# A change to a kernel

A Trainium2 kernel in raw Bass. Each change is traced through the code before it is run; then its result is given, and at the end why.

## The inputs

From the reference program:

~~~python
kernel_name = 'mk_flamingo_gated_d2_seqx_r4_8d3de0'
~~~

The reference program's inputs, by name, type and shape:

~~~text
x: float32 [16, 256, 256]
ctx_1024: float32 [16, 256, 256]
g_xattn: float32 [2]
g_ffn: float32 [2]
L0_xattn_Wq: float32 [256, 256]
L0_xattn_Wk: float32 [256, 256]
L0_xattn_Wv: float32 [256, 256]
L0_ffn_gate_w: float32 [32, 256]
L0_ffn_e_bias: float32 [32]
L0_ffn_up_w: float32 [32, 128, 256]
L0_ffn_down_w: float32 [32, 256, 128]
L0_ffn_shared_up_w: float32 [512, 256]
L0_ffn_shared_down_w: float32 [256, 512]
L1_xattn_wq: float32 [256, 256]
L1_xattn_bq: float32 [256]
L1_xattn_wk: float32 [256, 256]
L1_xattn_bk: float32 [256]
L1_xattn_wv: float32 [256, 256]
L1_xattn_bv: float32 [256]
L1_xattn_wo: float32 [256, 256]
L1_xattn_bo: float32 [256]
L1_ffn_W_fc: float32 [1024, 256]
L1_ffn_W_proj: float32 [256, 1024]
~~~

## The kernel

This version passes the check below. Parts that the changes do not touch are left out, as marked.

~~~python
from contextlib import ExitStack
import numpy as np
import concourse.bass as bass
from concourse import mybir
F32 = mybir.dt.float32
F16 = mybir.dt.float16
I32 = mybir.dt.int32
ALU = mybir.AluOpType
ACT = mybir.ActivationFunctionType
AX_X = mybir.AxisListType.X
P = 128
NB, SEQ, D = 16, 256, 256
# ... lines 13 to 17 left out
EXPERTS, SHARED = 32, 4
# ... lines 19 to 39 left out
    at = 0
# ... lines 41 to 64 left out
        self.sem = sem
        self.events = list(events)
    def at(self, g, event):
        return HEAD + g * len(self.events) + self.events.index(event) + 1
def wait(eng, sem, value):
    if not isinstance(value, int) or value > 0:
        eng.wait_ge(sem, value)
class Banks:
    def __init__(self, banks, full, read, steps):
        self.banks, self.full, self.read, self.steps = banks, full, read, list(steps)
# ... lines 75 to 83 left out
    def wait_free(self, eng, g, step):
        wait(eng, self.reader(step), self.read_at(g, step, 0))
# ... lines 86 to 89 left out
class Ring:
# ... lines 91 to 97 left out
    def wait_free(self, eng, step):
        wait(eng, self.reader(step), self.place[step] // len(self.banks))
# ... lines 100 to 103 left out
class Events:
    def __init__(self, sem, each=1):
        self.sem, self.each = sem, each
    def at(self, n, k=0):
        return n * self.each + k + 1
# ... lines 109 to 111 left out
def spike_thresholds():
    one = np.float32
    def spikes(drive):
        mem, n = one(0), 0
        for _ in range(STEPS):
            reset = one(mem - one(THRESHOLD) > 0)
            mem = one(BETA) * mem + drive - reset * one(THRESHOLD)
# ... lines 119 to 121 left out
    for n in range(1, STEPS + 1):
        none, some = 0, int(np.float32(2 * STEPS * THRESHOLD).view(np.int32))
        while some - none > 1:
            half = (none + some) // 2
            if spikes(np.int32(half).view(np.float32)) >= n:
# ... lines 127 to 160 left out
def build(nc, x, ctx, gates, weights0, weights_r, weights1, consts, ebias, bqk, bv, x_mid, ct_mid, xs, ys, den_mid, out):
    with ExitStack() as whole:
        sem = lambda name: whole.enter_context(nc.semaphore(name))
        psum = [whole.enter_context(nc.psum_tensor(f"bank{b}", [P, 512], F32)) for b in range(8)]
        def sb(name, shape, dt=F32, to=whole):
            return to.enter_context(nc.sbuf_tensor(name, shape, dt))
# ... lines 167 to 199 left out
        before = sb("before", [P, GROUPS + 1, EXPERTS], F16, layer0)
# ... lines 201 to 212 left out
        counted, tabled, tab_full, tab_in = (sem(f"t_{n}") for n in ("counted", "tabled", "tab_full", "tab_in"))
# ... lines 214 to 268 left out
        with ExitStack() as first:
# ... lines 270 to 313 left out
            NORM_AT, ROW_AT, F_AT, ROUTE_AT = 52, 61, 61, (69, 72, 75, 78, 81)
            LOGITS_AT = F_AT + 5
# ... lines 316 to 318 left out
            acc = psum[0:2]
# ... lines 320 to 337 left out
            down_done = Signal(sem("a_down_done"), range(SHARED))
# ... lines 339 to 354 left out
            def _(sp):
                def load_x(g):
                    wait(sp, x_out[g % 4], 16 * (g // 4))
# ... lines 358 to 367 left out
                load_x(0)
                load_x(1)
# ... lines 370 to 372 left out
                for g in range(GROUPS):
# ... lines 374 to 379 left out
                    if g + 2 < GROUPS:
                        load_x(g + 2)
# ... lines 382 to 390 left out
            def steps_pe(pe, g):
# ... lines 392 to 464 left out
                def down(f):
# ... lines 466 to 468 left out
                    for tt in range(TT):
                        mm = pe.matmul(acc[tt // 2][:, (tt % 2) * D:(tt % 2 + 1) * D], hid[:, f % NH, tt * P:(tt + 1) * P],
                                       weight0("down", f * D, D), start=f == 0 and tt % 2 == 0, stop=f == SHARED - 1,
                                       skip_group_check=True)
                    mm.then_inc(down_done.sem, 1)
                def rank():
                    pe.wait_ge(masked.sem, masked.at(g, 0))
                    wait(pe, tallied, g)
# ... lines 477 to 486 left out
                return ([(K_AT, project, "k", m, ctx_t) for m in range(2)]
# ... lines 488 to 492 left out
                        + [(F_AT + dt, turn_f, dt) for dt in range(DT)] + [(LOGITS_AT, logits)]
# ... lines 494 to 497 left out
            def _(pe):
# ... lines 499 to 502 left out
                wait(pe, tallied, GROUPS)
                pe.matmul(tab_bank[:, 0:EXPERTS], ones16[:, :], before[:, GROUPS, :], start=True, stop=True) \
                  .then_inc(counted, 1)
# ... lines 506 to 511 left out
            def steps_act(act, g):
                def high_ctx():
# ... lines 514 to 516 left out
                    nc.scalar.activation(ct_hi, ctx_t[:, :, :], ACT.Copy, scale=SX).then_inc(ctx_high.sem, 1)
                def turned_x(dt):
# ... lines 519 to 521 left out
                    nc.scalar.activation(xt[:, dt, :], ringf.bank(f"x{dt}")[:, :], ACT.Copy) \
                      .then_inc(ringf.reader(f"x{dt}"), 1)
                def values(n):
# ... lines 525 to 527 left out
                    nc.scalar.activation(val[:, 2 * n:2 * n + 2, :].rearrange("p t d -> p (t d)"),
                                         ringf.bank(f"v{n}")[:, :], ACT.Copy) \
# ... lines 530 to 542 left out
                def high_row():
                    act.wait_ge(normed[1].sem, normed[1].at(g, 0))
                    wait(act, sent[g % 3], SENT * (g // 3))
                    nc.scalar.activation(x_row[g % 3][:, :, 0, :], xn[1][:, :, :], ACT.Copy, scale=SX) \
                      .then_inc(row_high.sem, 1)
                def turned_f(dt):
# ... lines 549 to 551 left out
                    nc.scalar.activation(xf[:, dt, :], ringm.bank(f"f{dt}")[:, :], ACT.Copy) \
# ... lines 553 to 559 left out
                def rectify(f):
                    ringu.wait_full(act, g, f"up{f}")
                    act.wait_ge(down_done.sem, down_done.at(g, f) - NH)
# ... lines 563 to 567 left out
                return ([(0, high_ctx), (7, normalise, 0)]
                        + [(X_AT + 3, turned_x, dt) for dt in range(DT)]
                        + [(V_AT + 2 + 2 * n, values, n) for n in range(2)]
                        + [(ROW_AT - 1, normalise, 1), (ROW_AT, high_row),
                           (F_AT + 2, turned_f, 0), (F_AT + 3, turned_f, 1), (LOGITS_AT + 2, exponent)]
# ... lines 573 to 575 left out
            def _(act):
                def high_routed(e):
                    act.wait_ge(routed_in, 16 * (EXPERTS // AT_ONCE))
                    wait(act, routed_split, e)
                    nc.scalar.activation(routed_half(e, 0), raw(e), ACT.Copy, scale=SW).then_inc(routed_high, 1)
# ... lines 581 to 590 left out
            def steps_dve(dve, g):
# ... lines 592 to 721 left out
                def add_shared(n):
                    dve.wait_ge(down_done.sem, down_done.at(g, SHARED - 1))
                    rows = xs_tok[:, 2 * n:2 * n + 2, :].rearrange("p t d -> p (t d)")
                    V.scalar_tensor_tensor(out=rows, in0=acc[n][:, :], scalar=tanh_g[:, 1:2], in1=rows,
# ... lines 726 to 737 left out
            def _(dve):
# ... lines 739 to 746 left out
                def count_tiles():
                    for t in tiles:
                        V.memset(t[:, 0:16], 0.0)
                    dve.wait_ge(counted, 1)
# ... lines 751 to 813 left out
            def _(pool):
                for s in (*var_done, *rsqrt, *shifted, *normed, ctx_high, ctx_low, turned, summed, row_high, row_low, scored, masked,
                          slotted, weighed, hid_done, down_done, x_done):
# ... lines 817 to 820 left out
        with ExitStack() as second:
            y_slot = sb("y_slot", [P, GROUPS * TT, EXPERTS], to=second)
            y_top = sb("y_top", [P, GROUPS * TT, 8], to=second)
            y_at, y_in_step = (sb(n, [P, GROUPS * TT, TOP_K], I32, second) for n in ("y_at", "y_in_step"))
            NR, NX, NH, NY, NO = 3, 3, 3, 4, 8
            rows = [sb(f"row_tile{b}", [P, 2, 2, ROW_COLS], to=second) for b in range(NR)]
            NS = 6
            row_share = sb("row_share", [P, NS, 2, 2], to=second)
            xt = [sb(f"xt_tile{b}", [P, 2, 2 * DT, 2 * TILE], F16, second) for b in range(NX)]
            relu = sb("relu_tile", [P, 2, 4 * TILE], to=second)
            hid = sb("hid_tile", [P, 2, 4 * TILE], to=second)
            hid_hi, hid_lo = (sb(f"hid_tile_{n}", [P, NH, 4 * TILE], F16, second) for n in ("hi", "lo"))
            y = sb("y_tile", [P, NO, 2, D], to=second)
            stage1 = [sb(f"stage1_{n}", [P, STAGE[1]], to=second) for n in range(2)]
# ... lines 835 to 846 left out
            block = second.enter_context(nc.Block())
# ... lines 848 to 852 left out
            def _(sp):
# ... lines 854 to 865 left out
                for n in range(PAIRS + 6):
                    if n < PAIRS:
                        if 4 * n % BATCH_TILES == 0:
                            row_of += entries(sp, 0, 4 * n // BATCH_TILES, sets, EXPERTS * ROOM - TILE)
                        wait(sp, rows_full[1], n - NR + 1)
                        wait(sp, shared_out, n - NR + 1)
# ... lines 872 to 886 left out
            def _(pe):
# ... lines 888 to 890 left out
                def turn_rows(n):
                    pe.wait_ge(rows_loaded[n % NR], 64 * (n // NR + 1))
                    for j in range(2):
                        wait(pe, rows_turned[j], n)
# ... lines 895 to 900 left out
                def up(n):
                    for j in range(2):
                        pe.wait_ge(rows_turned[j], n + 1)
                    wait(pe, relu_done, n - 1)
# ... lines 905 to 910 left out
                def down(n):
                    pe.wait_ge(hid_lo_done, n + 1)
                    for j in range(2):
                        tile = 2 * n + j
                        wait(pe, y_done[tile % 2], (tile - NY) // 2 + 1)
# ... lines 916 to 934 left out
            def _(act):
                n1 = STAGE[1]
                def turned_rows(n):
                    act.wait_ge(rows_full[0], n + 1)
                    wait(act, up_full, n - NX + 1)
                    nc.scalar.activation(xt[n % NX][:, 0, :, :].rearrange("p c t -> p (c t)"),
                                         turn_bank[0][:, :].bitcast(F16), ACT.Copy).then_inc(rows_turned[0], 1)
                turned_rows(0)
                for n in range(PAIRS + LAG):
                    if n + 1 < PAIRS:
                        turned_rows(n + 1)
                    if n < PAIRS:
                        act.wait_ge(up_full, n + 1)
                        wait(act, hid_done, n - 1)
                        nc.scalar.activation(relu[:, n % 2, :], up_bank[n % 2][:, :], ACT.Relu, scale=1 / (SX * SW)) \
                          .then_inc(relu_done, 1)
                    if 1 <= n <= PAIRS:
                        m = n - 1
                        act.wait_ge(hid_done, m + 1)
                        wait(act, down_full, 2 * (m - NH + 1))
                        nc.scalar.activation(hid_hi[:, m % NH, :], hid[:, m % 2, :], ACT.Copy).then_inc(hid_hi_done, 1)
                    if n >= LAG:
                        tile = 2 * (n - LAG)
                        act.wait_ge(down_full, tile + 1)
                        wait(act, stored[tile // 2 % len(stored)], 16 * (tile // NO))
                        act.wait_ge(shared_out, tile // 2 + 1)
                        for h in range(2):
                            ins = nc.scalar.activation(y[:, tile % NO, h, :], y_bank[tile % NY][:, h * D:(h + 1) * D], ACT.Copy,
                                                       scale=row_share[:, tile // 2 % NS, 0, h:h + 1])
                        ins.then_inc(y_done[0], 1)
                    if n % 8 == 5 and n // 8 < PIECES1:
                        i = n // 8
                        act.wait_ge(loaded1[i % 2], i // 2 * 16 + 16)
                        nc.scalar.activation(w1_hi[:, i * n1:(i + 1) * n1], stage1[i % 2][:, :], ACT.Copy, scale=SW) \
                          .then_inc(rounded1, 1)
            @block.vector
            def _(dve):
# ... lines 972 to 997 left out
                def turned_rows(n):
                    dve.wait_ge(rows_full[1], n + 1)
                    wait(dve, up_full, n - NX + 1)
# ... lines 1001 to 1003 left out
                for n in range(PAIRS + LAG):
                    if n + 1 < PAIRS:
                        turned_rows(n + 1)
                    if n < PAIRS:
                        dve.wait_ge(relu_done, n + 1)
                        wait(dve, hid_hi_done, n - 1)
                        wait(dve, hid_lo_done, n - 1)
# ... lines 1011 to 1016 left out
                    if n >= LAG:
                        tile = 2 * (n - LAG) + 1
                        dve.wait_ge(down_full, tile + 1)
                        wait(dve, stored[tile // 2 % len(stored)], 16 * (tile // NO))
# ... lines 1021 to 1034 left out
            def _(pool):
# ... lines 1036 to 1038 left out
                for n in range(PAIRS):
                    if 4 * n % BATCH_TILES == 0:
                        expert_of += entries(pool, 2, 4 * n // BATCH_TILES, sets, EXPERTS - 1)
                    pool.wait_ge(rows_loaded[n % NR], 64 * (n // NR + 1))
                    for j in range(2):
                        wait(pool, y_done[j], n - NS + 1)
                    for s in range(4):
                        ins = nc.gpsimd.tensor_copy(row_share[:, n % NS, s // 2, s % 2:s % 2 + 1],
                                                    rows[n % NR][:, s // 2, s % 2, bass.ds(expert_of[4 * n + s] + D, 1)])
                    ins.then_inc(shared_out, 1)
        layer0.close()
        with ExitStack() as second:
            NXT, NST, NPR, BATCH = 6, 3, 8, 4
            NQ = NB
            x_tok = [sb(f"x1_tok{r}", [P, TT, D], to=second) for r in range(NXT)]
            xn = sb("xn1", [P, TT, D], to=second)
            xn_f = sb("xn1_f", [P, PAIR, D], to=second)
            stats, stats_x = (sb(f"stats1{n}", [P, TT, 6], to=second) for n in ("", "_x"))
            moments, moments_f = (sb(f"moments1{n}", [P, TT, 2], to=second) for n in ("", "_f"))
            var_eps, rstd = (sb(f"{n}1", [P, TT], to=second) for n in ("var_eps", "rstd"))
            var_eps_f, rstd_f = (sb(f"{n}1_f", [P, PAIR], to=second) for n in ("var_eps", "rstd"))
            xt_hi, xt_lo = (sb(f"xt1_{n}", [P, DT, T], F16, second) for n in ("hi", "lo"))
            ct = [sb(f"ct1{p}", [P, 2, DT, T], F16, second) for p in range(2)]
            qk = sb("qk", [P, 2, T], to=second)
            qk_hi, qk_lo = ([sb(f"qk_{n}{p}", [P, 4, T], F16, second) for p in range(2)] for n in ("hi", "lo"))
            v_one = [sb(f"v_one{p}", [P, TT, HEADS, 2 * HD], to=second) for p in range(2)]
            ROLES = 3 * HD
            q_stack, k_stack = ([sb(f"{n}_stack{r}", [P, HEADS // 2, SEQ], F16, second) for r in range(NST)] for n in "qk")
            row_max = [sb(f"row_max{b}", [P, 2, 2, HEADS // 2], to=second) for b in range(PAIR)]
            max_hi, max_lo = (sb(f"max_{n}", [HEADS, SEQ], F16, second) for n in ("hi", "lo"))
            prob = sb("prob", [P, NPR, 2, SEQ], to=second)
            mixed = [sb(f"mixed{b}", [P, 2, 2 * SEQ], to=second) for b in range(PAIR)]
            den = sb("den_rows", [P, 4 * 4 * SEQ // P], to=second)
            den_inv = sb("den_inv", [P, 4 * 4 * SEQ // P], to=second)
            inverse = sb("inverse", [P, 2, 2 * SEQ], to=second)
            att = sb("att", [P, 2, 4, SEQ], F16, second)
            att_hi, att_lo = (att[:, n, :, :] for n in range(2))
            xf_hi, xf_lo = (sb(f"xf1_{n}", [P, DT, SEQ], F16, second) for n in ("hi", "lo"))
# ... lines 1077 to 1083 stand in the diff
            ROW = 16
            TURN = PAIR * ROW
            NORM_X = 11
            FRONT = {"k0": 4, "k1": 7, "x0": 19, "x1": 21, "q0": 23, "q1": 25, "v0": 27, "v1": 29}
            FRONT0 = {"k0": 1, "k1": 3, "xs0": 12, "qs0": 14, "v0": 16, "v1": 18, "xs1": 30, "qs1": 33}
            norm_at = lambda g: NORM_X + 3 if g == 1 else NORM_X
            MAX_AT = TURN
            TURN_AT = MAX_AT + ROW
            EXP_AT = TURN_AT + 7
            MIXED = EXP_AT + ROW + 2
            DIVIDE = MIXED + 9
            WO_AT = DIVIDE + 5
# ... lines 1096 to 1103 stand in the diff
            firsts = Ring(psum[2:4], sem("c_first_full"), [sem(f"c_first_read{b}") for b in range(2)],
                          [(n, h) for n in range(NQ) for h in heads])
            seconds = Ring(psum[4:6], sem("c_second_full"), [sem(f"c_second_read{b}") for b in range(2)],
                           [(n, h) for n in range(NQ) for h in heads])
            front = Ring(psum[6:7], sem("c_front_full"), [sem("c_front_read")],
                         by_slot([(TURN * g + at, (g, s)) for g in range(GROUPS) for s, at in (FRONT if g else FRONT0).items()]
                                 + [(ROW * n + TURN_AT, (n, "turn")) for n in range(NQ)]))
            tail = Ring(psum[7:8], sem("c_tail_full"), [sem("c_tail_read")],
                        by_slot([(ROW * n + at, (n, s)) for n in range(NQ)
                                 for s, at in [("wo", WO_AT), ("f", F_AT)]
                                 + [(f"up{i}", UP_AT + 2 * i) for i in range(UPS)]]))
            ctx_in = [sem(f"c_ctx_in{p}") for p in range(2)]
            x_in, x_out = ([sem(f"c_x_{n}{r}") for r in range(NXT)] for n in ("in", "out"))
            y_added = [[sem(f"c_y_added{p}{n}") for n in range(TT // 2)] for p in range(2)]
            var_done, rsqrt, normed = (Events(sem(f"c_{n}")) for n in ("var", "rsqrt", "normed"))
            var_f, rsqrt_f, normed_f = (Events(sem(f"c_{n}_f")) for n in ("var", "rsqrt", "normed"))
            x_high = Events(sem("c_x_high"), DT)
            qk_high, qk_low = (Events(sem(f"c_qk_{n}"), 4) for n in ("high", "low"))
            values = Events(sem("c_values"), TT)
            stacked = [sem(f"c_stacked{r}") for r in range(NST)]
            STACKED = 12 * 16
            max_high, max_done = Events(sem("c_max_high")), Events(sem("c_max_done"))
            max_stacked = sem("c_max_stacked")
            mixing, mix_read = Events(sem("c_mixing"), HEADS // BATCH), Events(sem("c_mix_read"), 2)
            den_in, den_saved, inverse_in = sem("c_den_in"), sem("c_den_saved"), sem("c_inverse_in")
            inverted, att_done, att_high, att_low = (Events(sem(f"c_{n}")) for n in ("inverted", "att", "att_high", "att_low"))
            f_high = Events(sem("c_f_high"))
            y_got = [[sem(f"c_y_got{b}{n}") for n in range(2)] for b in range(PAIR)]
            y_next_got = [sem(f"c_y_next_got{n}") for n in range(2)]
            y_first = [prob[:, 2 * k:2 * k + 2, :, :].rearrange("p h k q -> p (h k q)") for k in range(TOP_K - 2)] \
                + [m[:, :, :].rearrange("p n q -> p (n q)") for m in mixed]
            y_next = [x_tok[r][:, :, :].rearrange("p t d -> p (t d)") for r in (4, 5)] \
                + [r[:, :, :].rearrange("p n q -> p (n q)") for r in (hid, inverse)] \
                + [att[:, :, :, :].rearrange("p n k q -> p (n k q)").bitcast(F32),
                   hid_half[:, :, :, :].rearrange("p n k q -> p (n k q)").bitcast(F32)]
            def norms(g, b=PAIR - 1):
                return PAIR + g - 1 if g else b
            def columns(b):
# ... lines 1142 to 1148 stand in the diff
                for t in range(GROUPS + BACK):
                    run(iter(range(TURN)), *[in_turn(back, TURN, steps_of(eng, t - back))
                                             for back in range(BACK, -1, -1) if 0 <= t - back < GROUPS])
            def sequences(g):
                return [(PAIR * g + b, ROW * b) for b in range(PAIR)]
            def x_of(n):
                return x_tok[n // PAIR % NXT][:, 2 * (n % PAIR):2 * (n % PAIR) + 2, :]
            def steps_sp(sp, g):
                def load_ctx(g):
                    if g >= 2:
                        front.wait_full(sp, (g - 2, "v1"))
                    sp.dma_start(ct[g % 2][:, :, :, :].rearrange("p n d t -> p (n d t)"), ct_mid[g]).then_inc(ctx_in[g % 2], 16)
                def load_x(g):
                    wait(sp, x_out[g % NXT], 16 * PAIR * (g // NXT))
                    if g in (4, 5):
                        sp.wait_ge(normed.sem, normed.at(norms(1)))
                    sp.dma_start(x_tok[g % NXT][:, :, :], x_mid[g]).then_inc(x_in[g % NXT], 16)
                def stack(n, to, first, roles):
                    sp.wait_ge(qk_low.sem, qk_low.at(g, first + (n if g == 0 and first == 2 else 1)))
                    if n >= NST:
                        seconds.wait_full(sp, (n - NST, HEADS - 1))
                    else:
                        sp.wait_ge(preset, 1)
                    cols = slice(n % PAIR * SEQ, (n % PAIR + 1) * SEQ)
                    for m in range(2):
                        for r, part in enumerate(roles):
                            sp.dma_start(to[n % NST][64 * m + r * HD:64 * m + (r + 1) * HD, :, :],
                                         part[g % 2][:, first + m, cols]).then_inc(stacked[n % NST], 16)
                def stack_max(n):
                    sp.wait_ge(max_done.sem, max_done.at(n))
                    for m in range(2):
                        for r, part in enumerate((max_hi, max_lo)):
                            at = 64 * m + ROLES + r
                            sp.dma_start(q_stack[n % NST][at:at + 1, :, :], part[8 * m:8 * m + 8, :]).then_inc(max_stacked, 16)
                def load_den(n):
                    sp.wait_ge(mix_read.sem, mix_read.at(n, 1))
                    sp.dma_start(den[:, :], mixed[n % PAIR][HD:HD + 97:32, :, :]).then_inc(den_in, 16)
                def save_den(n):
                    sp.wait_ge(inverted.sem, inverted.at(n))
                    sp.dma_start(den_mid[n % PAIR].rearrange("c (r k) -> (c r) k", k=den.shape[1]), den_inv[:, :]) \
                      .then_inc(den_saved, 16)
                def spread_den(n):
                    sp.wait_ge(den_saved, 16 * (n + 1))
                    for c in range(4):
                        sp.dma_start(inverse[32 * c:32 * c + 32, :, :].rearrange("p n q -> p (n q)"),
                                     den_mid[n % PAIR, c].partition_broadcast(32)).then_inc(inverse_in, 16)
                def store_x(n):
                    sp.wait_ge(fired.sem, fired.at(n))
                    b = n % PAIR
# ... lines 1198 to 1204 stand in the diff
                    k_at, q_at = (FRONT["q1"] - 2 + late, FRONT["q1"] + 1 + late) if g else (8.5 + .5 * n, FRONT0[f"qs{n}"] + 2)
                    steps += [(k_at, stack, n, k_stack, 0, (qk_hi, qk_hi, qk_lo)),
                              (q_at, stack, n, q_stack, 2, (qk_hi, qk_lo, qk_hi)),
                              (TURN_AT + 3 + late, stack_max, n), (MIXED + .5 + late, load_den, n),
                              (MIXED + 3 + late, save_den, n), (MIXED + 5 + late, spread_den, n),
                              (FIRED_AT + 1 + late, store_x, n)]
                return steps
            @block.sync
            def _(sp):
                sp.dma_start(ct[0][:, :, :, :].rearrange("p n d t -> p (n d t)"), ct_mid[0]).then_inc(ctx_in[0], 16)
                for g in range(2):
                    sp.dma_start(x_tok[g][:, :, :], x_mid[g]).then_inc(x_in[g], 16)
                turns(sp, steps_sp)
                for r in range(NXT):
                    sp.wait_ge(x_out[r], 16 * PAIR * len(range(r, GROUPS, NXT)))
            def steps_pe(pe, g):
                p = g % 2
                ct_hi, ct_lo = (ct[p][:, n, :, :] for n in range(2))
                def project(s, m, a_hi, a_lo):
                    front.wait_free(pe, (g, f"{s}{m}"))
                    if s == "k":
                        pe.wait_ge(ctx_in[p], 16 * (g // 2 + 1))
                    else:
                        front.wait_read(pe, (g, "x1"))
                    product(pe, front.bank((g, f"{s}{m}"))[:, :],
                            [(weight(w_hi, f"w{s}1", dt * D + m * P, P), weight(w_lo, f"w{s}1", dt * D + m * P, P),
                              a_hi[:, dt, :], a_lo[:, dt, :]) for dt in range(DT)]).then_inc(front.full, 1)
                def turn_first(b):
                    pe.wait_ge(normed.sem, normed.at(norms(0, b)))
                    front.wait_free(pe, (0, f"xs{b}"))
                    for dt in range(DT):
                        for qt in range(2):
                            at = dt * SEQ + qt * P
                            mm = pe.transpose(front.bank((0, f"xs{b}"))[:, at:at + P], xn[:, 2 * b + qt, dt * P:(dt + 1) * P], ident)
                    mm.then_inc(front.full, 1)
                def project_first(b):
# ... lines 1241 to 1294 left out
                def mix(n, i):
# ... lines 1296 to 1299 left out
                        pe.wait_ge(values.sem, values.at(g, 2 * b + 1))
                    if half == 0:
                        wait(pe, mix_read.sem, mix_read.at(n, i // 2) - 1)
                    for h in range(BATCH * i + BATCH - 2, BATCH * (i + 1)):
                        seconds.wait_read(pe, (n, h))
                    for kt in range(2):
                        for c in range(BATCH):
                            mm = pe.matmul(ubank[32 * c:32 * c + 32, half * SEQ:(half + 1) * SEQ],
                                           v_one[p][:, 2 * b + kt, BATCH * i + c, :],
                                           prob[:, (BATCH * i + c) % NPR, kt, :],
                                           start=kt == 0, stop=kt == 1, tile_position=(0, 32 * c))
                    mm.then_inc(mixing.sem, 1)
                def project_out(n):
                    tail.wait_free(pe, (n, "wo"))
                    pe.wait_ge(att_low.sem, att_low.at(n))
                    for qt in range(2):
                        mm = product(pe, tail.bank((n, "wo"))[:, qt * D:(qt + 1) * D],
                                     [(att_hi[:, k, qt * P:(qt + 1) * P], att_lo[:, k, qt * P:(qt + 1) * P],
                                       weight(w_hi, "wo", k * D, D), weight(w_lo, "wo", k * D, D)) for k in range(4)])
                    mm.then_inc(tail.full, 1)
                def turn_f(n):
                    pe.wait_ge(normed_f.sem, normed_f.at(n))
                    tail.wait_free(pe, (n, "f"))
                    for dt in range(DT):
                        for qt in range(2):
                            at = dt * SEQ + qt * P
                            mm = pe.transpose(tail.bank((n, "f"))[:, at:at + P], xn_f[:, qt, dt * P:(dt + 1) * P], ident)
                    mm.then_inc(tail.full, 1)
                def up(n, i):
                    tail.wait_read(pe, (n, "f"))
                    tail.wait_free(pe, (n, f"up{i}"))
                    for c in range(2):
                        f = 2 * i + c
                        mm = product(pe, tail.bank((n, f"up{i}"))[:, c * SEQ:(c + 1) * SEQ],
                                     [(weight(w_hi, "fc", (f * DT + dt) * P, P), weight(w_lo, "fc", (f * DT + dt) * P, P),
                                       xf_hi[:, dt, :], xf_lo[:, dt, :]) for dt in range(DT)])
# ... lines 1336 to 1342 stand in the diff
                        for qt in range(2):
                            at = c * SEQ + qt * P
                            for k, (a, b) in enumerate(parts3(hid_hi[:, i % 2, at:at + P], hid_lo[:, i % 2, at:at + P],
                                                              weight(w_hi, "proj", f * D, D), weight(w_lo, "proj", f * D, D))):
                                mm = pe.matmul(acc[:, qt * D:(qt + 1) * D], a, b, start=(f, qt, k) == (0, 0, 0),
                                               stop=f == FC - 1 and k == 2, skip_group_check=True)
                    mm.then_inc(down_done.sem, 1)
                places = FRONT if g else FRONT0
                steps = ([(places[f"k{m}"], project, "k", m, ct_hi, ct_lo) for m in range(2)]
                         + [(places[f"v{n}"], values_of, n) for n in range(2)])
                if g == 0:
                    steps += [(FRONT0[f"xs{b}"], turn_first, b) for b in range(PAIR)]
                    steps += [(FRONT0[f"qs{b}"], project_first, b) for b in range(PAIR)]
                else:
                    steps += [(FRONT[f"x{dt}"], turn_x, dt) for dt in range(DT)]
                    steps += [(FRONT[f"q{m}"], project, "q", m, xt_hi, xt_lo) for m in range(2)]
                for n, late in sequences(g):
                    steps += ([(EXP_AT + 2 * j + late, scores, n, j) for j in pairs]
                              + [(EXP_AT + BATCH * i + 5 + late, mix, n, i) for i in range(HEADS // BATCH)]
                              + [(MAX_AT + 2 * j + late, maxima, n, j) for j in pairs]
                              + [(TURN_AT + late, turn_max, n), (WO_AT + late, project_out, n), (F_AT + late, turn_f, n)]
                              + [(UP_AT + 2 * i + late, up, n, i) for i in range(UPS)]
                              + [(UP_AT + 2 * i + DOWN_LAG + late, down, n, i) for i in range(UPS)])
                return steps
            @block.tensor
            def _(pe):
                turns(pe, steps_pe)
            def steps_act(act, g):
                p = g % 2
                def biased(s, m, first, bias):
                    front.wait_full(act, (g, f"{s}{m}"))
                    if m == 0:
                        wait(act, qk_low.sem, qk_low.at(g, first) - 1)
                    nc.scalar.activation(qk[:, m, :], front.bank((g, f"{s}{m}"))[:, :], ACT.Identity,
                                         bias=bias_qk[:, bias + m:bias + m + 1], scale=1 / (SX * SW)) \
                      .then_inc(front.reader((g, f"{s}{m}")), 1)
# ... lines 1379 to 1382 left out
                    nc.scalar.activation(qk_hi[p][:, first + m, :], qk[:, m, :], ACT.Copy).then_inc(qk_high.sem, 1)
                def high_first(b):
                    front.wait_full(act, (0, f"xs{b}"))
                    nc.scalar.activation(xt_hi[:, :, columns(b)],
                                         front.bank((0, f"xs{b}"))[:, :].rearrange("p (d q) -> p d q", d=DT), ACT.Copy, scale=SX) \
                      .then_inc(x_high.sem, 1)
                def biased_first(b):
# ... lines 1390 to 1397 left out
                    nc.scalar.activation(qk_hi[0][:, 2:4, columns(b)], qk[:, :, columns(b)], ACT.Copy).then_inc(qk_high.sem, 1)
                def high_x(dt):
                    front.wait_full(act, (g, f"x{dt}"))
                    nc.scalar.activation(xt_hi[:, dt, :], front.bank((g, f"x{dt}"))[:, :], ACT.Copy, scale=SX) \
                      .then_inc(x_high.sem, 1)
                def high_max(n):
                    front.wait_full(act, (n, "turn"))
                    wait(act, max_stacked, 64 * n)
                    nc.scalar.activation(max_hi[:, :], front.bank((n, "turn"))[0:HEADS, 0:SEQ], ACT.Copy, scale=-1 / SM) \
                      .then_inc(max_high.sem, 1)
                def exponents(n, j):
                    for h in (2 * j, 2 * j + 1):
                        seconds.wait_full(act, (n, h))
                        if h % BATCH == 0:
                            wait(act, mixing.sem, mixing.at(n, h // BATCH) - NPR // BATCH)
                        nc.scalar.activation(prob[:, h % NPR, :, :], seconds.bank((n, h))[:, :], ACT.Exp,
                                             scale=float(HD) ** -0.5).then_inc(seconds.reader((n, h)), 1)
                def evacuate(n, half):
                    act.wait_ge(mixing.sem, mixing.at(n, 2 * half + 1))
                    wait(act, att_low.sem, att_low.at(n) - PAIR)
                    nc.scalar.activation(mixed[n % PAIR][:, half, :], ubank[:, :], ACT.Copy).then_inc(mix_read.sem, 1)
                def high_att(n):
                    act.wait_ge(att_done.sem, att_done.at(n))
                    if n > 0:
                        tail.wait_full(act, (n - 1, "wo"))
                    nc.scalar.activation(att_hi[:, :, :].rearrange("p n q -> p (n q)"),
                                         mixed[n % PAIR][:, :, :].rearrange("p n q -> p (n q)"), ACT.Copy) \
                      .then_inc(att_high.sem, 1)
                def high_f(n):
                    tail.wait_full(act, (n, "f"))
                    nc.scalar.activation(xf_hi[:, :, :].rearrange("p d q -> p (d q)"), tail.bank((n, "f"))[:, :], ACT.Copy,
                                         scale=SX).then_inc(f_high.sem, 1)
                def rectify(n, i):
                    tail.wait_full(act, (n, f"up{i}"))
                    wait(act, hid_low.sem, hid_low.at(n, i) - 2)
                    nc.scalar.activation(hid[:, i % 2, :], tail.bank((n, f"up{i}"))[:, :], ACT.Relu,
                                         scale=SF ** 0.5 / (SX * SW)).then_inc(tail.reader((n, f"up{i}")), 1)
                def square(n, i):
                    tail.wait_read(act, (n, f"up{i}"))
                    nc.scalar.activation(hid[:, i % 2, :], hid[:, i % 2, :], ACT.Square).then_inc(hid_done.sem, 1)
                def high(n, i):
# ... lines 1439 to 1444 stand in the diff
                    steps += [(FRONT0[f"qs{b}"] + .5, biased_first, b) for b in range(PAIR)]
                else:
                    steps = ([(FRONT[f"k{m}"] + 1, biased, "k", m, 0, 2) for m in range(2)]
                             + [(FRONT[f"x{dt}"] + .5, high_x, dt) for dt in range(DT)]
                             + [(FRONT[f"q{m}"] + .5, biased, "q", m, 2, 0) for m in range(2)])
                for n, late in sequences(g):
# ... lines 1451 to 1457 stand in the diff
            def _(act):
                turns(act, steps_act)
            V = nc.vector
            def steps_dve(dve, g):
                p = g % 2
                def moments_of(src, count, to, var, done):
                    for k in range(count):
                        V.bn_stats(stats[:, k, :], src[:, k, :])
                    dve.drain()
                    for k in range(count):
                        V.bn_aggr(to[:, k, :], stats[:, k, :])
                    dve.drain()
                    V.tensor_scalar(var[:, :], to[:, 0:count, 1], EPS, None, ALU.add).then_inc(done.sem, 1)
                def add_first(b, k):
                    if (b, k) == (0, 0):
                        dve.wait_ge(x_in[0], 16)
                    if k % 4 == 0:
                        dve.wait_ge(y_got[b][k // 4], 2 * min(4, TOP_K - k) * 16)
                    dve.drain()
                    rows = x_of(b).rearrange("p t d -> p (t d)")
                    V.tensor_tensor(rows, rows, y_first[k][:, b * 2 * D:(b + 1) * 2 * D], ALU.add)
                def add_next(k):
                    if k == 0:
                        dve.wait_ge(x_in[1], 16)
                    if k % 4 == 0:
                        dve.wait_ge(y_next_got[k // 4], TT * min(4, TOP_K - k) * 16)
                    dve.drain()
                    rows = x_tok[1][:, :, :].rearrange("p t d -> p (t d)")
                    V.tensor_tensor(rows, rows, y_next[k], ALU.add)
                def moments_first(b):
                    dve.drain()
                    tts = slice(2 * b, 2 * b + 2)
                    moments_of(x_of(b), PAIR, moments[:, tts, :], var_eps[:, tts], var_done)
                def normalise_first(b):
                    dve.wait_ge(rsqrt.sem, rsqrt.at(norms(0, b)))
                    for tt in (2 * b, 2 * b + 1):
# ... lines 1494 to 1568 left out
                def invert(n):
                    dve.wait_ge(den_in, 16 * (n + 1))
                    wait(dve, den_saved, 16 * n)
                    V.reciprocal(den_inv[:, :], den[:, :]).then_inc(inverted.sem, 1)
                def divide(n):
                    dve.wait_ge(inverse_in, 64 * (n + 1))
                    V.tensor_tensor(mixed[n % PAIR][:, :, :], mixed[n % PAIR][:, :, :], inverse[:, :, :], ALU.mult) \
                     .then_inc(att_done.sem, 1)
                def low_att(n):
                    dve.wait_ge(att_high.sem, att_high.at(n))
                    V.tensor_tensor(att_lo[:, :, :].rearrange("p n q -> p (n q)"),
                                    mixed[n % PAIR][:, :, :].rearrange("p n q -> p (n q)"),
                                    att_hi[:, :, :].rearrange("p n q -> p (n q)"), ALU.subtract).then_inc(att_low.sem, 1)
                def add_attention(n):
                    tail.wait_full(dve, (n, "wo"))
                    V.scalar_tensor_tensor(out=x_of(n), in0=tail.bank((n, "wo"))[:, :].rearrange("p (q d) -> p q d", q=2),
                                           scalar=step_of[:, 2:3], in1=x_of(n), op0=ALU.mult, op1=ALU.add) \
                     .then_inc(tail.reader((n, "wo")), 1)
                def moments_of_f(n):
                    tail.wait_read(dve, (n, "wo"))
                    wait(dve, normed_f.sem, normed_f.at(n) - 1)
                    moments_of(x_of(n), PAIR, moments_f, var_eps_f, var_f)
                def normalise_f(n):
                    dve.wait_ge(rsqrt_f.sem, rsqrt_f.at(n))
                    if n > 0:
                        tail.wait_full(dve, (n - 1, "f"))
                    for k in range(PAIR):
                        ins = V.tensor_scalar(xn_f[:, k, :], x_of(n)[:, k, :], moments_f[:, k, 0:1], rstd_f[:, k:k + 1],
                                              ALU.subtract, ALU.mult)
                    ins.then_inc(normed_f.sem, 1)
                def low_f(n):
                    dve.wait_ge(f_high.sem, f_high.at(n))
                    V.scalar_tensor_tensor(out=xf_lo[:, :, :].rearrange("p d q -> p (d q)"), in0=tail.bank((n, "f"))[:, :],
                                           scalar=SX, in1=xf_hi[:, :, :].rearrange("p d q -> p (d q)"),
                                           op0=ALU.mult, op1=ALU.subtract).then_inc(tail.reader((n, "f")), 1)
                def low_hid(n, i):
                    dve.wait_ge(hid_high.sem, hid_high.at(n, i))
                    V.tensor_tensor(hid_lo[:, i % 2, :], hid[:, i % 2, :], hid_hi[:, i % 2, :], ALU.subtract) \
                     .then_inc(hid_low.sem, 1)
# ... lines 1608 to 1618 stand in the diff
                def add_spikes(n):
                    dve.wait_ge(counted.sem, counted.at(n))
                    V.scalar_tensor_tensor(out=x_of(n), in0=spikes[:, :].rearrange("p (q d) -> p q d", q=2),
                                           scalar=step_of[:, 3:4], in1=x_of(n), op0=ALU.mult, op1=ALU.add) \
                     .then_inc(fired.sem, 1)
                places = FRONT if g else FRONT0
                steps = ([(places[f"k{m}"] + 2, low_qk, m, 0) for m in range(2)]
                         + [(places[f"v{n}"] + 1, add_bias_v, n) for n in range(2)])
                if g == 0:
                    xs0, qs0, xs1, qs1 = (FRONT0[s] for s in ("xs0", "qs0", "xs1", "qs1"))
                    steps += [(xs0 - 3 + .1 * k, add_first, 0, k) for k in range(TOP_K)]
                    steps += [(xs0 - 2, moments_first, 0), (xs0 - 1, normalise_first, 0), (xs0 + 1, low_first, 0)]
                    steps += [(xs0 + 1.2 + .1 * k, add_first, 1, k) for k in range(4)]
                    steps += [(qs0 + 1, low_q_first, 0)]
                    steps += [(xs1 - 4 + .1 * k, add_first, 1, k) for k in range(4, TOP_K)]
                    steps += [(xs1 - 3, moments_first, 1), (xs1 - 1, normalise_first, 1), (xs1 + 1, low_first, 1),
                              (qs1 + 1.5, low_q_first, 1)]
                else:
                    if g == 1:
                        steps += [((9, 9.5, 11, 11.5, 13, 13.2)[k], add_next, k) for k in range(TOP_K)]
                    steps += ([(norm_at(g), moments_x), (norm_at(g) + 2.4, more_moments_x), (norm_at(g) + 2.6, last_moments_x),
                               (norm_at(g) + 4.2, normalise, 0), (norm_at(g) + 4.8, normalise, 1)]
                              + [(FRONT[f"x{dt}"] + 1, low_x, dt) for dt in range(DT)]
                              + [(FRONT[f"q{m}"] + 1.5, low_qk, m, 2) for m in range(2)])
                for n, late in sequences(g):
                    steps += ([(MAX_AT + 2 * j + 1 + late, row_maxima, n, j) for j in pairs]
                              + [(TURN_AT + 2 + late, low_max, n), (MIXED + 3 + late, invert, n), (DIVIDE + late, divide, n),
                                 (DIVIDE + 2 + late, low_att, n), (WO_AT + 1 + late, add_attention, n),
                                 (WO_AT + 1 + late, moments_of_f, n), (WO_AT + 3.5 + late, normalise_f, n),
                                 (F_AT + .4 + late, low_f, n)]
                              + [(UP_AT + 2 * i + 3 + late, low_hid, n, i) for i in range(UPS)]
                              + [(COUNT_AT + at + late, count, n, k) for k, at in enumerate(COUNTS)]
                              + [(FIRED_AT + late, add_spikes, n)])
                return steps
            @block.vector
# ... lines 1654 to 1671 left out
            def steps_pool(pool, g):
# ... lines 1673 to 1704 left out
                for n, late in sequences(g):
                    steps += [(WO_AT + 2 + late, power_f, n)]
# ... lines 1707 to 1765 left out
~~~

## The check

Each version is built for the chip and then run in the instruction-level simulator with its race detector on. The run must end, and the outputs must be finite and agree with the reference within bounds. A version can fail by a data race, a semaphore race, a deadlock, NaN or inf, wrong values, a read of memory that it has not written, or a refusal by the build. The simulator fills memory that was never written with NaN and refuses most reads of bytes that still belong to an earlier tile.

## Change 1, to the kernel above

~~~diff
--- before.py
+++ after.py
@@ -1077,7 +1077,7 @@
             hid = sb("hid1", [P, 2, 2 * SEQ], to=second)
             hid_half = sb("hid1_half", [P, 2, 2, 2 * SEQ], F16, second)
             hid_hi, hid_lo = (hid_half[:, n, :, :] for n in range(2))
-            spikes = sb("spikes", [P, 2 * D], to=second)
+            drive, spikes = (sb(n, [P, 2 * D], to=second) for n in ("drive", "spikes"))
             LEAST_DRIVE = spike_thresholds()
             heads, pairs = range(HEADS), range(HEADS // 2)
             UPS = FC // 2
@@ -1096,8 +1096,8 @@
             F_AT, UP_AT = WO_AT + 6, WO_AT + 8
             DOWN_LAG = 4
             COUNT_AT = UP_AT + 2 * (UPS - 1) + DOWN_LAG + 1
-            COUNTS = (0, 1.5, 4.5, 5.5, 6.2)
-            FIRED_AT = COUNT_AT + 8
+            COUNTS = (7, 9, 11, 12, 13)
+            FIRED_AT = COUNT_AT + 14
             LAST = FIRED_AT + ROW + 1
             BACK = LAST // TURN
             acc, ubank = psum[0], psum[1]
@@ -1142,7 +1142,7 @@
                 return slice(b * SEQ, (b + 1) * SEQ)
             hid_done, hid_high, hid_low, down_done = (Events(sem(f"c_{n}"), UPS)
                                                       for n in ("hid", "hid_high", "hid_low", "down"))
-            counted, fired = Events(sem("c_counted")), Events(sem("c_fired"))
+            driven, counted, fired = (Events(sem(f"c_{n}")) for n in ("driven", "counted", "fired"))
             preset = sem("c_preset")
             block = second.enter_context(nc.Block())
             def turns(eng, steps_of):
@@ -1198,7 +1198,7 @@
                     sp.dma_start(out[g][:, 2 * b:2 * b + 2, :], x_of(n)).then_inc(x_out[g % NXT], 16)
                 steps = []
                 if g + 2 < GROUPS:
-                    steps += [(8, load_x, g + 2)]
+                    steps += [(15, load_x, g + 2)]
                 if g + 1 < GROUPS:
                     steps += [(10, load_ctx, g + 1)]
                 for n, late in sequences(g):
@@ -1336,7 +1336,7 @@
                     mm.then_inc(tail.full, 1)
                 def down(n, i):
                     if i == 0:
-                        wait(pe, counted.sem, counted.at(n) - 1)
+                        wait(pe, driven.sem, driven.at(n) - 1)
                     pe.wait_ge(hid_low.sem, hid_low.at(n, i))
                     for c in range(2):
                         f = 2 * i + c
@@ -1439,6 +1439,10 @@
                     act.wait_ge(hid_done.sem, hid_done.at(n, i))
                     wait(act, down_done.sem, down_done.at(n, i) - 2)
                     nc.scalar.activation(hid_hi[:, i % 2, :], hid[:, i % 2, :], ACT.Copy).then_inc(hid_high.sem, 1)
+                def take_drive(n):
+                    act.wait_ge(down_done.sem, down_done.at(n, UPS - 1))
+                    wait(act, counted.sem, counted.at(n) - 1)
+                    nc.scalar.activation(drive[:, :], acc[:, :], ACT.Copy).then_inc(driven.sem, 1)
                 if g == 0:
                     steps = [(FRONT0[f"k{m}"] + 1, biased, "k", m, 0, 2) for m in range(2)]
                     steps += [(FRONT0[f"xs{b}"] + .5, high_first, b) for b in range(PAIR)]
@@ -1451,7 +1455,8 @@
                     steps += ([(TURN_AT + 1 + late, high_max, n)]
                               + [(EXP_AT + 2 * j + 1 + late, exponents, n, j) for j in pairs]
                               + [(EXP_AT + 8 * (half + 1) + 2 + late, evacuate, n, half) for half in range(2)]
-                              + [(DIVIDE + 1 + late, high_att, n), (F_AT + 1 + late, high_f, n)]
+                              + [(DIVIDE + 1 + late, high_att, n), (F_AT + 1 + late, high_f, n),
+                                 (COUNT_AT + late, take_drive, n)]
                               + [(UP_AT + 2 * i + 1 + late, step, n, i) for i in range(UPS) for step in (rectify, square, high)])
                 return steps
             @block.scalar
@@ -1608,11 +1613,11 @@
                 def count(n, k):
                     least = LEAST_DRIVE[k] * (SW * SF)
                     if k == 0:
-                        dve.wait_ge(down_done.sem, down_done.at(n, UPS - 1))
-                        V.tensor_scalar(spikes[:, :], acc[:, :], least, None, ALU.is_ge)
+                        dve.wait_ge(driven.sem, driven.at(n))
+                        V.tensor_scalar(spikes[:, :], drive[:, :], least, None, ALU.is_ge)
                     else:
                         dve.drain()
-                        ins = V.scalar_tensor_tensor(out=spikes[:, :], in0=acc[:, :], scalar=least,
+                        ins = V.scalar_tensor_tensor(out=spikes[:, :], in0=drive[:, :], scalar=least,
                                                      in1=spikes[:, :], op0=ALU.is_ge, op1=ALU.add)
                         if k == STEPS - 1:
                             ins.then_inc(counted.sem, 1)
~~~

### Trace

1. The hunks, in order.
   - `drive` is added beside `spikes`: [P, 512] fp32 in SBUF.
   - `COUNTS` moves to (7, 9, 11, 12, 13) and `FIRED_AT` to `COUNT_AT + 14`. `LAST` and `BACK` follow.
   - A semaphore `c_driven` joins `counted` and `fired`.
   - SP's `load_x` moves from slot 8 to slot 15 (`x_tok`, `x_out`).
   - PE's `down(n, 0)` waits on `driven` instead of `counted`.
   - ACT gains `take_drive`, which reads `acc` (`psum[0]`), writes `drive` and increments `driven`. It is scheduled at `COUNT_AT + late`.
   - DVE's `count` waits on `driven` and reads `drive` instead of `acc`.

2. Sizes and names. `drive` holds 2 * 256 fp32, 2 KiB per partition. The printed second-layer tiles come to roughly 150 KiB if HEADS is 16; the weights and constants are left out, so no total forms, and the growth is small. One semaphore is added; the full count is not printed. The generator yields "drive" then "spikes", matching the unpacking, and three `Events` match three names.

3. Operands. `nc.scalar.activation(drive[:, :], acc[:, :], ACT.Copy)` has ScalarE read a PSUM bank of 512 fp32 and write SBUF in fp32. The Trainium skill's PSUM page allows ScalarE reads there, and its ScalarE page gives internal compute as fp32, so a Copy without scale should leave the value the comparison sees unchanged. `scalar_tensor_tensor` now takes `drive` and `spikes`, both SBUF inputs from partition 0, so they start in the same quadrant. Shapes are all [128, 512].

4. Who writes `drive` before its first read? For n = 0, `take_drive` waits `down_done.at(0, UPS - 1)`, which is UPS, and its `counted` wait is `counted.at(0) - 1 = 0`, skipped. The Copy then raises `driven` to 1. `count(0, 0)` waits `driven.at(0) = 1`. All 512 columns are written before the first read. For n = 15 the waits are `down_done` 16*UPS, `counted` 15 and then `driven` 16. The increments ride on the producing instructions.

5. Can the Copy for n + 1 overwrite `drive` while DVE still reads n? `take_drive(n + 1)` waits `counted` at n + 1. That increment rides on `count(n, STEPS - 1)`, the last of five reads. Each of counts 1 to 4 is preceded by `dve.drain()`, so the earlier reads are finished by then. For n = 7, the Copy of 8 needs `counted` = 8, which the last count of 7 supplies. The write-after-read closes.

6. Can PE restart `acc` while ACT reads it? `down(n, 0)` waits `driven.at(n) - 1 = n`, which is the completion of the Copy of n - 1. For n = 1 the wait is 1. Later downs on PE come behind it. On the other side, ACT starts only after the last down of n has incremented `down_done`, and the skill's TensorE page says matmuls complete in program order. DVE no longer touches this bank in `count`, and the only printed writer of `acc` in these turns is `down`. No bank conflict is left in the printed lines.

7. Does `spikes` gain a hazard? `add_spikes(n)` waits `counted.at(n)` before reading it, at relative slot `COUNT_AT + 14`. `count(n + 1, 0)` rewrites it on the same engine at `COUNT_AT + 16 + 7`, nine slots later. `count(n + 1, 0)` waits for `driven`, and for every pair but the last other DVE work with drains lies between. At the other end, `count(n, 4)` sits at +13, before +14. The sequences of one buffer do not cross.

8. The slot numbers, with FC not printed; take UPS = 4 as a trial. `WO_AT` = 87, `F_AT` = 93, `UP_AT` = 95, `COUNT_AT` = 95 + 6 + 4 + 1 = 106. The counts fall at 113, 115, 117, 118, 119; `FIRED_AT` = 120; stores at 121 + late. `LAST` = 120 + 17 = 137, and `BACK` = 137 // 32 = 4, so `turns` covers slots up to 159 and no late step is dropped.

9. Is there a cycle of waits through these slots? In sequence 0: last down on PE at 105, `take_drive` at 106, `count` at 113 to 119, `add_spikes` at 120, store at 121. In sequence 1: `down(1, 0)` at 115 waits on the Copy at 106; `take_drive(1)` at 122 waits on the count at 119. Across groups, sequence 2's `take_drive` is at 138 and waits on sequence 1's last count at 135. Each wait points to an earlier slot, also when wrapped into a later turn, since `in_turn` keys on slot plus turn. ACT's block at 122 can hold up later ACT work, but the counts at 113 to 119 need only `driven` and nothing after slot 122.

10. Does SP's load meet its stores? `load_x(g + 2)` in turn g waits `x_out[(g + 2) % 6]` at `32 * ((g + 2) // 6)`. For g = 4 this loads group 6 into slot 0 and waits 32, needing both stores of group 0. They sit at slot 121 (turn 3, slot 25) and slot 137 (turn 4, slot 9). The load is at turn 4, slot 15, after both. At the old slot 8 it would have stood before the store at 9, so the move matters. For g = 5, group 7 waits on group 1's stores by the same offsets. If UPS were 6, the late store would land at 141, slot 13, still before 15.

11. Is the load still early enough? Group g + 2 starts its norm in turn g + 2 at slot 11, which comes well after slot 15 of turn g. `load_x(4)` runs in turn 2 and waits `normed.at(norms(1))`, produced in turn 1 near slot 18; `load_x(5)` runs in turn 3. This protects the part of `y_next` that lies in `x_tok[4]` and `x_tok[5]`. Neither `drive` nor `spikes` is among the aliased tiles. In turn 0, the slot 15 load follows `load_ctx` at 10 and precedes the q stack at 16; its `x_out` wait is zero.

12. Does any left-out line depend on the old meaning of `counted`? Its printed waiters are `add_spikes` and `take_drive`, both on the last count. `store_x(n)` waits `fired.at(n)`, so a later `FIRED_AT` delays the store.

13. Weighing. The riskiest new access is ACT's read of `acc` beside PE's next accumulation; `wait(pe, driven.sem, driven.at(n) - 1)` closes it, and the `counted` wait closes the reuse of `drive`. The slot order on SP stays acyclic because the load moved past slot 9. No fault is met in the printed lines; the forecast is that the version passes, with unprinted totals of space and semaphores the remaining doubt.

Verdict before the run: it passes the check (chance of passing: 91 in 100).

### Result

The version passed the check.

## Why change 1 passed

A near version deadlocked:

~~~text
DeadlockException: Deadlock detected!
simulate(): machine quiescent with 6 timeline(s) still parked — deadlock:
  Core 0: SP waits for an instruction of its own.
  Core 0: SP is stuck at I-21405 (DMACopy, kernel.py:1165): c_x_out0 (Sem203) is 16 and must be >= 32. SP I-21407 (DMACopy, kernel.py:1198) would add 16, but comes 1 instruction after this wait, on the same engine; 2 more instructions would add to it.
  Core 0: PE is stuck at I-23367 (EventSemaphore, just before kernel.py:1269): c_first_read0 (Sem186) is 54 and must be >= 55. DVE I-29103 (TensorReduce, kernel.py:1565) would add 1, but comes 2 instructions after I-29100, where DVE is stuck; 73 more instructions would add to it.
[cut]
~~~

From that version to this one:

~~~diff
--- before.py
+++ after.py
@@ -1199,5 +1199,5 @@
                 steps = []
                 if g + 2 < GROUPS:
-                    steps += [(8, load_x, g + 2)]
+                    steps += [(15, load_x, g + 2)]
                 if g + 1 < GROUPS:
                     steps += [(10, load_ctx, g + 1)]
~~~

The version holds because SP issues its stores before the load that waits on them. `load_x(6)` runs in turn 4 and waits `16 * PAIR * (g // NXT)` = 32 on `x_out[0]`, which takes both stores of group 0. With UPS = 4, `FIRED_AT` is 106 + 14 = 120, so the stores stand at slot 121 (turn 3, slot 25) and at slot 137 (turn 4, slot 9). `steps += [(15, load_x, g + 2)]` places the load after both.

The near version keeps slot 8, one slot ahead of the second store. Its message shows this: `c_x_out0` "is 16 and must be >= 32", and SP I-21407 "would add 16, but comes 1 instruction after this wait, on the same engine". The message thus states the rule: an engine waits for an increment that stands later on its own queue. PE's stop is likely downstream.

The old slot was safe under the old `FIRED_AT = COUNT_AT + 8` = 114, where the second store fell at 131, slot 3 of turn 4.

The new buffer is closed separately: `driven` guards the accumulator bank against `down`, and `counted` guards `drive` against the next Copy.

On a chip. No chip run of this version is shown, and a pass in the simulator leaves that open.

The trace in hindsight. The forecast was right. Step 10 decided it: it places the second store at turn 4, slot 9 and says that the old slot 8 would have stood before it, which is the near version's deadlock. 

Step 8 took UPS = 4 as a trial. The near run supports it: the store comes directly after the blocked load, while UPS = 5 would put it at slot 11, behind `load_ctx` at 10.

Step 9 says `in_turn` "keys on slot plus turn"; that function's lines are left out. Step 13 ranks the accumulator bank as riskiest, though the load slot was the narrower place. The pass settles, for the simulator, the doubts over space and semaphore totals.

To carry over. When a change delays a step in a slot-scheduled kernel, recompute modulo the turn where its dependent stores land, and check that each wait on the same engine queue still comes after the increments it needs.
